# A change to a kernel

A Trainium2 kernel in raw Bass. Each change is traced through the code before it is run; then its result is given, and at the end why.

## The inputs

From the reference program:

~~~python
kernel_name = 'mk_xattn_ffn_d1_seqx_r4_b0bbc6'
~~~

The reference program's inputs, by name, type and shape:

~~~text
x: float32 [16, 128, 1024]
ctx_4096: float32 [16, 128, 1024]
L0_xattn_Wq: float32 [128, 128]
L0_xattn_bq: float32 [128]
L0_xattn_Wk: float32 [128, 128]
L0_xattn_bk: float32 [128]
L0_xattn_Wv: float32 [128, 128]
L0_xattn_bv: float32 [128]
L0_xattn_Wo: float32 [128, 128]
L0_xattn_bo: float32 [128]
L0_ffn_w1: int32 [22016, 64]
L0_ffn_s1: float32 [44032]
L0_ffn_w2: int32 [22016, 64]
L0_ffn_s2: float32 [44032]
L0_ffn_w3: int32 [22016, 64]
L0_ffn_s3: float32 [44032]
~~~

## The kernel

This version passes the check below. Parts that the changes do not touch are left out, as marked.

~~~python
import concourse.bass as bass
from concourse import mybir
from contextlib import ExitStack
def kernel_body(nc, x, ctx_in, wq, bq, wk, bk, wv, bv, wo, bo, w1, s1, w2, s2, w3, s3, out):
    fp32, fp16, i32 = mybir.dt.float32, mybir.dt.float16, mybir.dt.int32
    ALU, ACT, AX = mybir.AluOpType, mybir.ActivationFunctionType, mybir.AxisListType
    B, D, L = x.shape
    P = 128
    H = 8
    LH = L // H
    HH = H // 2
    HL = HH * LH
    G = 64
    F = w1.shape[0] * 2 * G // L
    NT = -(-F // P)
    LAST = F - (NT - 1) * P
    K = L // P
    T = B * D
    TW = 512
    TS = T // TW
    TOK = TW // P
    YG = TOK * L // 512
    GT = TS * YG
    ROWG = F // G
    MB = L // (2 * P)
    EPS = 1e-5
    SCALE = float(LH) ** -0.5
    XS = 10
# ... lines 29 to 34 stand in the diff
        def sem(name):
            return stack.enter_context(nc.semaphore(name))
        acc = sb("acc", [P, B, L], fp32)
        xT_hi = sb("xT_hi", [P, K, T], fp16)
        xT_lo = sb("xT_lo", [P, K, T], fp16)
        shared = sb("shared", [P, 10 * L], fp32)
        w13_even = sb("w13_even", [P, 4 * L], fp16)
# ... lines 42 to 49 stand in the diff
        wT = sb("wT", [P, 4, P], fp32)
        bq_row = sb("bq_row", [P, P], fp32)
        bk_row = sb("bk_row", [P, P], fp32)
        bv_col = sb("bv_col", [P, 1], fp32)
# ... lines 54 to 59 stand in the diff
        prod = sb("prod", [P, 1], fp32)
        a_scale = sb("a_scale", [P, 1], fp32)
        h_scale = sb("h_scale", [P, 1], fp32)
        y_scale = sb("y_scale", [P, 1], fp32)
# ... lines 64 to 81 left out
        ctx = [part(0, 1), part(1, 1)]
        vbuf = [part(2, 1), part(3, 1)]
        xn, qT, kT, prob, wop, x2 = (part(n, 1) for n in range(4, 10))
        w_nat = part(9, 1)
        h_hi = [part(0, 1, fp16), part(1, 1, fp16)]
        h_lo = [part(2, 1, fp16), part(3, 1, fp16)]
        silu_sb = [part(4, 1)[:, 0:TW], part(4, 1)[:, TW:2 * TW]]
        h32 = [part(5, 1)[:, 0:TW], part(5, 1)[:, TW:2 * TW]]
        w13 = [w13_even[:, :], part(6, 2, fp16)]
        w2T = [part(8, 1, fp16), part(9, 1, fp16)]
        def w13_at(slot, which, half):
            o = (2 * which + half) * L
            return w13[slot][:, o:o + L]
        def w2_at(slot, half, odd):
            return w2T[slot][:, half * L:(half + 1) * L].rearrange("p (m r c) -> p r m c", m=MB, r=2)[:, odd]
# ... lines 97 to 111 stand in the diff
        x_in = [sem("x_in0"), sem("x_in1")]
        c_in = [sem("c_in0"), sem("c_in1")]
        s_bn1, s_mv1, s_ln1, s_rstd1, s_xn = (sem(n) for n in ("s_bn1", "s_mv1", "s_ln1", "s_rstd1", "s_xn"))
        s_bn2, s_mv2, s_ln2, s_rstd2, s_x2 = (sem(n) for n in ("s_bn2", "s_mv2", "s_ln2", "s_rstd2", "s_x2"))
        s_nb1, s_nb2 = sem("s_nb1"), sem("s_nb2")
        s_q, s_k, s_v = sem("s_q"), sem("s_k"), sem("s_v")
        s_qe, s_ke, s_ve = sem("s_qe"), sem("s_ke"), sem("s_ve")
# ... lines 119 to 124 left out
        s_wope = sem("s_wope")
        s_att = sem("s_att")
        s_res = sem("s_res")
        s_xT = sem("s_xT")
        s_xhi, s_xlo = sem("s_xhi"), sem("s_xlo")
        raw_in = [sem("raw_in0"), sem("raw_in1")]
        s_unp = sem("s_unp")
        s_wf, s_whi, s_wlo = sem("s_wf"), sem("s_whi"), sem("s_wlo")
        s_turn = sem("s_turn")
        w_in = [sem("w1_in"), sem("w3_in"), sem("w2_in")]
        s_ab = sem("s_ab")
# ... lines 136 to 141 stand in the diff
                eng.wait_ge(s, count)
        def num(at):
            return 2 * at[0] + at[1]
        def nxt(at):
# ... lines 146 to 185 stand in the diff
                dst = raw[:, slot, :]
                after(sp, s_unp, n - 1)
                if m < 2:
# ... lines 189 to 197 stand in the diff
                else:
# ... lines 199 to 208 stand in the diff
                load_batch((u, 0))
                load_batch((u, 1))
            load_weights((0, 0), 2)
            with sp.Fori(0, (NT - 2) // 2) as u:
# ... lines 213 to 229 stand in the diff
            pool.wait_ge(s_ident, 2)
            for m in (ident, ident16):
                nc.gpsimd.affine_select(out=m[:, :], in_=m[:, :], compare_op=ALU.not_equal, fill=1.0, base=0,
# ... lines 233 to 243 left out
            def rstd_2(at):
                rstd(num(at), s_ln2, ln2, s_rstd2, rstd2, s_nb2, nb2, s_x2)
# ... lines 246 to 252 left out
            def att_step(at, first=False, ahead=True):
                if not first:
                    rstd_2(prv(at))
                scale_prob(at)
                if ahead:
                    rstd_1(nxt(nxt(at)))
            def split(at, m):
# ... lines 260 to 267 stand in the diff
                nc.gpsimd.tensor_tensor(w_nat16[:, slot, 1, :], f, w_nat16[:, slot, 0, :], ALU.subtract).then_inc(s_wlo, 1)
            def h_low(at, t):
                n = TS * num(at) + t
                o = t * TW
# ... lines 272 to 304 stand in the diff
                b = num(at)
                for hf in range(2):
                    act.wait_ge(s_v, 2 * b + hf + 1)
                    after(act, s_att, 2 * (b - 1))
                    nc.scalar.activation(vbuf[at[1]][:, hf * HL:(hf + 1) * HL], v_ps[hf][:, :], ACT.Identity,
                                         bias=bv_col[:, 0:1]).then_inc(s_ve, 1)
            def exps(at):
                b = num(at)
                for h in range(H):
                    hf, o = h // HH, (h % HH) * LH
                    if h % HH == 0:
                        act.wait_ge(s_nmax, 2 * b + hf + 1)
                        after(act, s_wop, 2 * b)
# ... lines 318 to 329 stand in the diff
                    act.wait_ge(s_xT, 2 * b + hf + 1)
                    nc.scalar.activation(xT_hi[:, hf * K // 2:(hf + 1) * K // 2, bass.ds(b * D, D)],
                                         t_ps[hf][:, :].rearrange("p (k s) -> p k s", s=D), ACT.Copy).then_inc(s_xhi, 1)
# ... lines 333 to 339 left out
            def norm_2(at):
                norm(num(at), s_nb2, nb2, rstd2, x2, s_xT, s_x2)
# ... lines 342 to 352 left out
            def weight_slot(at, m):
                n, slot, _ = mat(at, m)
                i = num(at)
                if m < 2:
                    after(act, s_ab, TS * (i - 1))
                    dst = w13[at[1]][:, 2 * m * L:2 * (m + 1) * L]
                else:
                    after(act, s_y, GT * (i - 1))
                    dst = w2T[at[1]]
                act.wait_ge(s_wlo, n + 1)
# ... lines 363 to 384 stand in the diff
            att_step((0, 0), first=True)
            att_step((0, 1))
# ... lines 387 to 428 stand in the diff
                    pe.wait_ge(s_qe, 2 * b + hf + 1)
                    pe.wait_ge(s_ke, 2 * b + hf + 1)
                    after(pe, s_exp, H * (b - 1) + HH * (hf + 1))
                    for h in range(HH):
                        c = cols(hf * HH + h)
                        mm = nc.tensor.matmul(s_ps[hf][:, cols(h)], qT[:, c], kT[:, c], start=True, stop=True)
                    mm.then_inc(s_score, 1)
            def turn_x(at, v_next):
                b = num(at)
                pe.wait_ge(s_x2, b + 1)
                for hf in range(2):
                    if v_next:
                        pe.wait_ge(s_ve, 2 * (b + 2) + hf + 1)
                    else:
                        after(pe, s_xlo, 2 * (b - 1) + hf + 1)
# ... lines 444 to 459 stand in the diff
                    pe.wait_ge(s_ve, 2 * b + hf + 1)
                    if not last:
# ... lines 462 to 477 stand in the diff
                dst = (a_ps, b_ps)[m][t % 2]
                if t == 0 and part_of == 0:
                    pe.wait_ge(w_in[m], 16 * (num(at) + 1))
                if piece == 0:
                    after(pe, s_h, n - 1)
                tok = slice(t * TW, (t + 1) * TW)
                hi, lo = w13_at(at[1], m, 0), w13_at(at[1], m, 1)
# ... lines 485 to 490 left out
            def down(at, t, g):
# ... lines 492 to 494 left out
                if g == 0:
                    pe.wait_ge(s_hlo, TS * num(at) + t + 1)
                after(pe, s_acc, n if t == g == 0 else n - 1)
                tok, odd = cols(t * TOK + g // 2), g % 2
                dst = o_ps[g % 2][:, :].rearrange("p (m c) -> p m c", m=MB)
                hi, lo = h_hi[at[1]], h_lo[at[1]]
# ... lines 501 to 514 stand in the diff
            project((0, 0))
            att_step((0, 0), first=True)
            att_step((0, 1))
# ... lines 518 to 541 stand in the diff
            def stats(b, src, st, mv, ln, s_bn, s_mv, s_ln, scale):
                gate()
                for hf in range(2):
                    nc.vector.bn_stats(st[:, hf, :], src[:, hf * 512:(hf + 1) * 512]).then_inc(s_bn, 1)
# ... lines 546 to 553 left out
            def stats_1(at):
                b = num(at)
                dve.wait_ge(x_in[at[1]], 16 * (at[0] + 1))
                after(dve, s_nb1, b)
                stats(b, x_row(b), stats1, mv1, ln1, s_bn1, s_mv1, s_ln1, 1.0)
            def stats_2(at):
                b = num(at)
                dve.wait_ge(s_res, 2 * (b + 1))
                after(dve, s_nb2, b)
                stats(b, x_row(b), stats2, mv2, ln2, s_bn2, s_mv2, s_ln2, 2.0 ** (-2 * XS))
            def copy_q(at, hf):
                b = num(at)
                dve.wait_ge(s_q, 2 * b + hf + 1)
                bias = bq_row[:, :].unsqueeze(1).to_broadcast([P, HH, P])
                nc.vector.scalar_tensor_tensor(out=qT[:, hf * HL:(hf + 1) * HL].rearrange("p (h o) -> p h o", h=HH),
                                               in0=q_ps[hf][:, :].rearrange("p (h o) -> p h o", h=HH), scalar=SCALE,
                                               in1=bias, op0=ALU.mult, op1=ALU.add).then_inc(s_qe, 1)
            def copy_k(at, hf):
                b = num(at)
                dve.wait_ge(s_k, 2 * b + hf + 1)
                bias = bk_row[:, :].unsqueeze(1).to_broadcast([P, HH, P])
                nc.vector.tensor_tensor(kT[:, hf * HL:(hf + 1) * HL].rearrange("p (h o) -> p h o", h=HH),
                                        k_ps[hf][:, :].rearrange("p (h o) -> p h o", h=HH), bias, ALU.add).then_inc(s_ke, 1)
            def maxes(at):
                b = num(at)
                for hf in range(2):
                    dve.wait_ge(s_score, 2 * b + hf + 1)
                    after(dve, s_exp, H * b)
                    nc.vector.tensor_reduce(nmax[:, hf * HH:(hf + 1) * HH], s_ps[hf][:, :].rearrange("p (h e) -> p h e", h=HH),
                                            AX.X, ALU.max, negate=True).then_inc(s_nmax, 1)
            def invert(at, hf):
                b = num(at)
# ... lines 586 to 598 stand in the diff
                for hf in range(2):
                    dve.wait_ge(s_xhi, 2 * b + hf + 1)
# ... lines 601 to 619 stand in the diff
            def unpack(at, m):
                n, slot, nth = mat(at, m)
                i = num(at)
                dve.wait_ge(raw_in[slot], 32 * (nth + 1))
                after(dve, s_wlo, n - 1)
                if m < 2:
# ... lines 626 to 631 stand in the diff
                    high, high_src = dst[:, :, 0:4:3, :], src[:, :, 0:3:2, :]
                    low, low_src = dst[:, :, 1:3, :], src[:, :, 0:2, :]
                nc.vector.tensor_scalar(high, high_src, 4, None, ALU.arith_shift_right)
                nc.vector.tensor_scalar(low, low_src, 28, 28, ALU.logical_shift_left, ALU.arith_shift_right).then_inc(s_unp, 1)
                f = q_int[:, slot, :].bitcast(fp32)
# ... lines 637 to 643 stand in the diff
                    s = s2_sb[:, :, bass.ds(2 * i, 2)].unsqueeze(3).to_broadcast([P, 2 * MB, 2, G])
                dve.wait_ge(s_unp, n + 1)
                nc.vector.tensor_tensor(w, q, s, ALU.mult).then_inc(s_wf, 1)
            def make_h(at, t):
                n = TS * num(at) + t
                dve.wait_ge(s_silu, n + 1)
                after(dve, s_hlo, n - 1)
                nc.vector.scalar_tensor_tensor(out=h32[t % 2], in0=b_ps[t % 2][:, :], scalar=h_scale[:, 0:1],
                                               in1=silu_sb[t % 2], op0=ALU.mult, op1=ALU.mult).then_inc(s_h, 1)
            def add_y(at, t, g):
                n = GT * num(at) + YG * t + g
                dve.wait_ge(s_y, n + 1)
                a = acc[:, t * TOK + g // 2, :].rearrange("p (m c r) -> p r m c", m=MB, r=2)[:, g % 2]
# ... lines 657 to 680 stand in the diff
            nc.vector.tensor_scalar(pow2[:, :].bitcast(i32), smax_all[:, :].bitcast(i32), 0x7F800000, None,
                                    ALU.bitwise_and).then_inc(s_pow, 1)
            dve.wait_ge(s_pow, 2)
            nc.vector.reciprocal(winv[:, :], pow2[:, :]).then_inc(s_pow, 1)
            dve.wait_ge(s_pow, 3)
            nc.vector.tensor_scalar(a_scale[:, :], pow2[:, 0:1], 2.0 ** -(XS + WS), None, ALU.mult).then_inc(s_pow, 1)
            nc.vector.tensor_scalar(h_scale[:, :], winv[:, 0:1], 2.0 ** -(XS + WS + HSH), None, ALU.mult).then_inc(s_pow, 1)
            nc.vector.tensor_scalar(prod[:, :], pow2[:, 0:1], pow2[:, 1:2], 2.0 ** (HSH - WS), ALU.mult, ALU.mult).then_inc(s_pow, 1)
            dve.wait_ge(s_pow, 6)
# ... lines 690 to 721 stand in the diff
    import numpy as _np
    import concourse.bacc as _bacc
# ... lines 724 to 736 left out
~~~

## The check

Each version is built for the chip and then run in the instruction-level simulator with its race detector on. The run must end, and the outputs must be finite and agree with the reference within bounds. A version can fail by a data race, a semaphore race, a deadlock, NaN or inf, wrong values, a read of memory that it has not written, or a refusal by the build. The simulator fills memory that was never written with NaN and refuses most reads of bytes that still belong to an earlier tile.

## Change 1, to the kernel above

~~~diff
--- before.py
+++ after.py
@@ -29,6 +29,7 @@
     WS = 11
     HSH = 13
     TINY = 2.0 ** -40
+    LAG = YG + 2
     with ExitStack() as stack:
         def sb(name, shape, dt):
             return stack.enter_context(nc.sbuf_tensor(name, shape, dt))
@@ -42,8 +43,9 @@
         raw = sb("raw", [P, 2, 12 * G], i32)
         q_int = sb("q_int", [P, 2, L], i32)
         w_nat16 = sb("w_nat16", [P, 2, 2, L], fp16)
-        s1_sb = sb("s1_sb", [P, NT, 2 * K], fp32)
-        s3_sb = sb("s3_sb", [P, NT, 2 * K], fp32)
+        s1_sb = sb("s1_sb", [P, NT - 1, 2 * K], fp32)
+        s3_sb = sb("s3_sb", [P, NT - 1, 2 * K], fp32)
+        s31_sb = sb("s31_sb", [P, 2 * K], fp32)
         s2_sb = sb("s2_sb", [P, 2 * MB, ROWG + 1], fp32)
         ident = sb("ident", [P, P], fp32)
         ident16 = sb("ident16", [P, P], fp16)
@@ -54,6 +56,7 @@
         bo_col = sb("bo_col", [P, 1], fp32)
         neg_half = sb("neg_half", [P, 1], fp32)
         smax = sb("smax", [P, 3], fp32)
+        smax31 = sb("smax31", [P, 1], fp32)
         smax_all = sb("smax_all", [P, 3], fp32)
         pow2 = sb("pow2", [P, 3], fp32)
         winv = sb("winv", [P, 3], fp32)
@@ -97,15 +100,16 @@
         bank = [stack.enter_context(nc.psum_tensor(f"bank{n}", [P, 512], fp32)) for n in range(8)]
         q_ps, k_ps, v_ps, s_ps = bank[0:2], bank[2:4], bank[4:6], bank[6:8]
         wop_ps, y_ps, t_ps = bank[0:2], bank[2:4], bank[4:6]
-        a_ps, b_ps, o_ps = [bank[0], bank[2]], [bank[1], bank[3]], [bank[4], bank[5]]
-        s_zero = sem("s_zero")
+        a_ps, b_ps, o_ps, end_ps = [bank[0], bank[2]], [bank[1], bank[3]], bank[4:6], bank[6:8]
         s_scales = sem("s_scales")
         s_proj_in = sem("s_proj_in")
+        s_bias_in = sem("s_bias_in")
         s_ident = sem("s_ident")
         s_projT = sem("s_projT")
         s_proj = sem("s_proj")
         s_bias = sem("s_bias")
         s_smax = sem("s_smax")
+        s_smax31 = sem("s_smax31")
         s_smax_all = sem("s_smax_all")
         s_pow = sem("s_pow")
         s_sc = sem("s_sc")
@@ -136,6 +140,8 @@
         s_silu, s_h, s_hhi, s_hlo = sem("s_silu"), sem("s_h"), sem("s_hhi"), sem("s_hlo")
         s_y = sem("s_y")
         s_acc = sem("s_acc")
+        s_y_end = sem("s_y_end")
+        s_acc_end = sem("s_acc_end")
         s_out = sem("s_out")
         def after(eng, s, count):
             if not (type(count) is int and count <= 0):
@@ -146,40 +152,25 @@
             return (at[0], 1) if at[1] == 0 else (at[0] + 1, 0)
         def prv(at):
             return (at[0], 0) if at[1] == 1 else (at[0] - 1, 1)
+        END = ((NT - 1) // 2, 1)
+        def is_end(at):
+            return type(at[0]) is int and at == END
         def mat(at, m):
+            if is_end(at) and m == 2:
+                return 3 * NT - 2, 0, (3 * NT - 2) // 2
             return 3 * num(at) + m, (3 * at[1] + m) % 2, 3 * at[0] + (3 * at[1] + m) // 2
         w1_rows = w1.rearrange("(h c) j -> h c j", c=K)
         w3_rows = w3.rearrange("(h c) j -> h c j", c=K)
         w2_rows = w2.rearrange("(m p r) j -> p m r j", p=P, r=ROWG)
-        tiles = range(NT)
         block = stack.enter_context(nc.Block())
         @block.sync
         def _(sp):
-            with nc.allow_non_contiguous_dma(reason="biases, one value per partition, once"):
-                for n, w in enumerate((wq, wk, wv, wo)):
-                    sp.dma_start(w_nat[:, n * P:(n + 1) * P], w).then_inc(s_proj_in, 16)
-                sp.dma_start(bq_row[:, :], bq.rearrange("(a o) -> a o", a=1).to_broadcast([P, P])).then_inc(s_proj_in, 16)
-                sp.dma_start(bk_row[:, :], bk.rearrange("(a o) -> a o", a=1).to_broadcast([P, P])).then_inc(s_proj_in, 16)
-                sp.dma_start(bv_col[:, :], bv.rearrange("(o a) -> o a", a=1)).then_inc(s_proj_in, 16)
-                sp.dma_start(bo_col[:, :], bo.rearrange("(o a) -> o a", a=1)).then_inc(s_proj_in, 16)
             def load_batch(at):
                 b = num(at)
                 after(sp, s_mv1, b - 1)
                 sp.dma_start(acc[:, bass.ds(b, 1), :], x[bass.ds(b, 1)].rearrange("b s l -> s b l")).then_inc(x_in[at[1]], 16)
                 after(sp, s_v, 2 * (b - 1))
                 sp.dma_start(ctx[at[1]], ctx_in[bass.ds(b, 1)].rearrange("b s l -> s (b l)")).then_inc(c_in[at[1]], 16)
-            load_batch((0, 0))
-            load_batch((0, 1))
-            sp.wait_ge(s_zero, 3)
-            full = (NT - 1) * P
-            with nc.allow_non_contiguous_dma(reason="scales, once"):
-                for s, s_sb in ((s1, s1_sb), (s3, s3_sb)):
-                    rows = s.rearrange("(h g) -> h g", g=2 * K)
-                    sp.dma_start(s_sb[:, 0:NT - 1, :], rows[0:full].rearrange("(i p) g -> p i g", p=P)).then_inc(s_scales, 16)
-                    sp.dma_start(s_sb[0:LAST, NT - 1, :], rows[full:F]).then_inc(s_scales, 16)
-                pairs = s2.rearrange("(m p r k) -> m p r k", p=P, r=2, k=ROWG)
-                for m in range(MB):
-                    sp.dma_start(s2_sb[:, 2 * m:2 * m + 2, 0:ROWG], pairs[m]).then_inc(s_scales, 16)
             def load_weights(at, m):
                 n, slot, _ = mat(at, m)
                 i = num(at)
@@ -189,9 +180,9 @@
                     src = w1_rows if m == 0 else w3_rows
                     d = dst[:, 0:K * G].rearrange("p (c j) -> p c j", c=K)
                     half = K // 2
-                    if type(i) is int and i == NT - 1:
-                        for c in (0, half):
-                            sp.dma_start(d[0:LAST, c:c + half, :], src[i * P:F, c:c + half, :]).then_inc(raw_in[slot], 16)
+                    if is_end(at):
+                        for rows, w in ((d[0:LAST], w3_rows), (d[LAST:P], w1_rows)):
+                            sp.dma_start(rows, w[i * P:F]).then_inc(raw_in[slot], 16)
                     else:
                         for c in (0, half):
                             sp.dma_start(d[:, c:c + half, :], src[bass.ds(i * P, P), c:c + half, :]).then_inc(raw_in[slot], 16)
@@ -199,10 +190,12 @@
                     d = dst.rearrange("p (m r j) -> p m r j", m=MB, r=3)
                     first = ROWG // 2 + i
                     sp.dma_start(d[:, :, 0:1, :], w2_rows[:, :, bass.ds(i, 1), :]).then_inc(raw_in[slot], 16)
-                    if type(i) is int and i == NT - 1:
+                    if is_end(at):
                         sp.dma_start(d[:, :, 1:2, :], w2_rows[:, :, first:first + 1, :]).then_inc(raw_in[slot], 16)
                     else:
                         sp.dma_start(d[:, :, 1:3, :], w2_rows[:, :, bass.ds(first, 2), :]).then_inc(raw_in[slot], 16)
+            load_batch((0, 0))
+            load_batch((0, 1))
             load_weights((0, 0), 0)
             load_weights((0, 0), 1)
             with sp.Fori(1, B // 2) as u:
@@ -213,17 +206,14 @@
                 for at in ((u, 1), (u + 1, 0)):
                     for m in range(3):
                         load_weights(at, m)
-            for m in range(3):
-                load_weights(((NT - 1) // 2, 1), m)
+            load_weights(END, 0)
+            load_weights(END, 2)
             with sp.Fori(0, B) as b:
-                sp.wait_ge(s_acc, GT * (NT - 1) + 2 * (b + 1))
+                sp.wait_ge(s_acc_end, 2 * (b + 1))
                 sp.dma_start(out[bass.ds(b, 1)].rearrange("b s l -> s b l"), acc[:, bass.ds(b, 1), :]).then_inc(s_out, 16)
             sp.wait_ge(s_out, 16 * B)
         @block.gpsimd
         def _(pool):
-            nc.gpsimd.memset(s1_sb[:, :, :], 0.0).then_inc(s_zero, 1)
-            nc.gpsimd.memset(s3_sb[:, :, :], 0.0).then_inc(s_zero, 1)
-            nc.gpsimd.memset(s2_sb[:, :, :], 0.0).then_inc(s_zero, 1)
             nc.gpsimd.memset(neg_half[:, :], -0.5)
             nc.gpsimd.memset(ident16[:, :], 0.0).then_inc(s_ident, 1)
             nc.gpsimd.memset(ident[:, :], 0.0).then_inc(s_ident, 1)
@@ -260,8 +250,8 @@
                 n, slot, _ = mat(at, m)
                 f = q_int[:, slot, :].bitcast(fp32)
                 pool.wait_ge(s_wf, n + 1)
-                before = (m + 1) % 3
-                after(pool, w_in[before], 16 * (num(at) + 1 if m == 2 else num(at)))
+                before, tile = ((m + 1) % 3, num(at) + m // 2) if not is_end(at) or m < 2 else (2, num(at))
+                after(pool, w_in[before], 16 * tile)
                 gate()
                 nc.gpsimd.tensor_scalar(w_nat16[:, slot, 0, :], f, 1.0, 1.0, ALU.mult, ALU.mult).then_inc(s_whi, 1)
                 pool.wait_ge(s_whi, n + 1)
@@ -272,33 +262,39 @@
                 pool.wait_ge(s_hhi, n + 1)
                 nc.gpsimd.tensor_tensor(h_lo[at[1]][:, o:o + TW], h32[t % 2], h_hi[at[1]][:, o:o + TW],
                                         ALU.subtract).then_inc(s_hlo, 1)
-            def ffn_step(at, ahead=True):
+            def ffn_step(at):
                 for t in range(TS):
-                    if ahead and t < 3:
+                    if t < 3 and not (t == 1 and is_end(nxt(at))):
                         split(nxt(at), t)
                     h_low(at, t)
             rstd_1((0, 0))
-            pool.wait_ge(s_smax, 3)
-            nc.gpsimd.partition_all_reduce(smax_all[:, :], smax[:, :], P, bass.bass_isa.ReduceOp.max).then_inc(s_smax_all, 1)
             rstd_1((0, 1))
             att_step((0, 0), first=True)
+            pool.wait_ge(s_smax, 5)
+            nc.gpsimd.partition_all_reduce(smax_all[:, :], smax[:, :], P, bass.bass_isa.ReduceOp.max).then_inc(s_smax_all, 1)
             att_step((0, 1))
+            split((0, 0), 0)
+            split((0, 0), 1)
             with pool.Fori(1, B // 2 - 1) as u:
                 att_step((u, 0))
                 att_step((u, 1))
-            split((0, 0), 0)
-            att_step((B // 2 - 1, 0), ahead=False)
-            split((0, 0), 1)
-            att_step((B // 2 - 1, 1), ahead=False)
-            rstd_2((B // 2 - 1, 1))
+            last = B // 2 - 1
+            att_step((last, 0), ahead=False)
+            att_step((last, 1), ahead=False)
+            rstd_2((last, 1))
+            h_low((0, 0), 0)
             split((0, 0), 2)
-            ffn_step((0, 0))
+            h_low((0, 0), 1)
+            split((0, 1), 0)
+            h_low((0, 0), 2)
+            split((0, 1), 1)
+            h_low((0, 0), 3)
+            split((0, 1), 2)
             ffn_step((0, 1))
             with pool.Fori(1, NT // 2 - 1) as u:
                 ffn_step((u, 0))
                 ffn_step((u, 1))
             ffn_step((NT // 2 - 1, 0))
-            ffn_step(((NT - 1) // 2, 1), ahead=False)
         @block.scalar
         def _(act):
             def copy_v(at):
@@ -318,12 +314,12 @@
                         after(act, s_rinv, 2 * b)
                     nc.scalar.activation(prob[:, h * LH:(h + 1) * LH], s_ps[hf][:, o:o + LH], ACT.Exp,
                                          bias=nmax[:, h:h + 1], accum_out=rsum[:, h:h + 1]).then_inc(s_exp, 1)
-            def copy_wop(at):
+            def copy_wop(at, ps=wop_ps):
                 b = num(at)
                 for hf in range(2):
                     act.wait_ge(s_wop, 2 * b + hf + 1)
                     after(act, s_att, 2 * b)
-                    nc.scalar.activation(wop[:, hf * HL:(hf + 1) * HL], wop_ps[hf][:, :], ACT.Copy).then_inc(s_wope, 1)
+                    nc.scalar.activation(wop[:, hf * HL:(hf + 1) * HL], ps[hf][:, :], ACT.Copy).then_inc(s_wope, 1)
             def x_high(at):
                 b = num(at)
                 for hf in range(2):
@@ -363,22 +359,47 @@
                 nc.scalar.sem_inc(s_turn, 1)
                 act.dma_start(dst.rearrange("p (c r) -> p c r", r=P), w_nat16[:, slot, :, :].rearrange("p h l -> p (h l)"),
                               transpose=True).then_inc(w_in[m], 16)
-            def ffn_step(at, ahead=True):
+            def silu(at, t):
+                n = TS * num(at) + t
+                act.wait_ge(s_ab, n + 1)
+                after(act, s_h, n - 1)
+                if is_end(at):
+                    nc.scalar.activation(silu_sb[t % 2][0:LAST], a_ps[t % 2][LAST:P, :], ACT.Silu,
+                                         scale=a_scale[LAST:P, 0:1]).then_inc(s_silu, 1)
+                else:
+                    nc.scalar.activation(silu_sb[t % 2], a_ps[t % 2][:, :], ACT.Silu, scale=a_scale[:, 0:1]).then_inc(s_silu, 1)
+            def h_high(at, t):
+                rows = slice(0, LAST if is_end(at) else P)
+                act.wait_ge(s_h, TS * num(at) + t + 1)
+                after(act, s_y, GT * (num(at) - 1))
+                nc.scalar.activation(h_hi[at[1]][rows, t * TW:(t + 1) * TW], h32[t % 2][rows], ACT.Copy).then_inc(s_hhi, 1)
+            def ffn_step(at):
                 for t in range(TS):
-                    n = TS * num(at) + t
-                    act.wait_ge(s_ab, n + 1)
-                    nc.scalar.activation(silu_sb[t % 2], a_ps[t % 2][:, :], ACT.Silu, scale=a_scale[:, 0:1]).then_inc(s_silu, 1)
+                    silu(at, t)
                     if t == 0:
                         weight_slot(at, 2)
-                    elif t < 3 and ahead:
+                    elif t < 3 and not is_end(at) and not (t == 2 and is_end(nxt(at))):
                         weight_slot(nxt(at), t - 1)
-                    act.wait_ge(s_h, n + 1)
-                    after(act, s_y, GT * (num(at) - 1))
-                    nc.scalar.activation(h_hi[at[1]][:, t * TW:(t + 1) * TW], h32[t % 2], ACT.Copy).then_inc(s_hhi, 1)
+                    h_high(at, t)
+            with nc.allow_non_contiguous_dma(reason="biases and scales, once"):
+                for n, w in enumerate((wq, wk, wv, wo)):
+                    act.dma_start(w_nat[:, n * P:(n + 1) * P], w).then_inc(s_proj_in, 16)
+                act.dma_start(bq_row[:, :], bq.rearrange("(a o) -> a o", a=1).to_broadcast([P, P])).then_inc(s_bias_in, 16)
+                act.dma_start(bk_row[:, :], bk.rearrange("(a o) -> a o", a=1).to_broadcast([P, P])).then_inc(s_bias_in, 16)
+                act.dma_start(bv_col[:, :], bv.rearrange("(o a) -> o a", a=1)).then_inc(s_bias_in, 16)
+                act.dma_start(bo_col[:, :], bo.rearrange("(o a) -> o a", a=1)).then_inc(s_bias_in, 16)
+                full = (NT - 1) * P
+                for s, s_sb, half in ((s1, s1_sb, slice(LAST, P)), (s3, s3_sb, slice(0, LAST))):
+                    rows = s.rearrange("(h g) -> h g", g=2 * K)
+                    act.dma_start(s_sb[:, :, :], rows[0:full].rearrange("(i p) g -> p i g", p=P)).then_inc(s_scales, 16)
+                    act.dma_start(s31_sb[half, :], rows[full:F]).then_inc(s_scales, 16)
+                pairs = s2.rearrange("(m p r k) -> m p r k", p=P, r=2, k=ROWG)
+                for m in range(MB):
+                    act.dma_start(s2_sb[:, 2 * m:2 * m + 2, 0:ROWG], pairs[m]).then_inc(s_scales, 16)
             act.wait_ge(s_projT, 4)
             for n in range(4):
                 nc.scalar.activation(wT[:, n, :], bank[6][:, n * P:(n + 1) * P], ACT.Copy).then_inc(s_proj, 1)
-            act.wait_ge(s_proj_in, 16 * 8)
+            act.wait_ge(s_bias_in, 16 * 4)
             norm_1((0, 0))
             copy_v((0, 0))
             norm_1((0, 1))
@@ -387,42 +408,57 @@
             with act.Fori(1, B // 2 - 1) as u:
                 att_step((u, 0))
                 att_step((u, 1))
-            att_step((B // 2 - 1, 0), ahead=False)
-            att_step((B // 2 - 1, 1), last=True, ahead=False)
-            norm_2((B // 2 - 1, 1))
-            x_high((B // 2 - 1, 1))
+            last = B // 2 - 1
             weight_slot((0, 0), 0)
             weight_slot((0, 0), 1)
+            att_step((last, 0), ahead=False)
+            exps((last, 1))
+            norm_2((last, 0))
+            copy_wop((last, 1), ps=bank[2:4])
+            x_high((last, 0))
             act.wait_ge(s_pow, 8)
-            ffn_step((0, 0))
+            silu((0, 0), 0)
+            h_high((0, 0), 0)
+            norm_2((last, 1))
+            silu((0, 0), 1)
+            x_high((last, 1))
+            h_high((0, 0), 1)
+            act.wait_ge(s_att, 2 * B)
+            weight_slot((0, 0), 2)
+            silu((0, 0), 2)
+            weight_slot((0, 1), 0)
+            h_high((0, 0), 2)
+            weight_slot((0, 1), 1)
+            silu((0, 0), 3)
+            h_high((0, 0), 3)
             ffn_step((0, 1))
             with act.Fori(1, NT // 2 - 1) as u:
                 ffn_step((u, 0))
                 ffn_step((u, 1))
             ffn_step((NT // 2 - 1, 0))
-            ffn_step(((NT - 1) // 2, 1), ahead=False)
+            ffn_step(END)
         @block.tensor
         def _(pe):
             def cols(n, w=P):
                 return slice(n * w, (n + 1) * w)
             def project(at):
                 b = num(at)
+                pe.wait_ge(c_in[at[1]], 16 * (at[0] + 1))
+                for hf in range(2):
+                    after(pe, s_res, 2 * (b - 2) + hf + 1)
+                    for h in range(HH):
+                        mm = nc.tensor.matmul(k_ps[hf][:, cols(h)], ctx[at[1]][:, cols(hf * HH + h)], wT[:, 1, :], start=True, stop=True)
+                    mm.then_inc(s_k, 1)
+                for hf in range(2):
+                    after(pe, s_ve, 2 * (b - 1) + hf + 1)
+                    after(pe, s_xlo, 2 * (b - 3) + hf + 1)
+                    nc.tensor.matmul(v_ps[hf][:, :], wT[:, 2, :], ctx[at[1]][:, cols(hf, HL)], start=True, stop=True).then_inc(s_v, 1)
                 pe.wait_ge(s_xn, b + 1)
-                pe.wait_ge(c_in[at[1]], 16 * (at[0] + 1))
                 for hf in range(2):
                     after(pe, s_wope, 2 * (b - 2) + hf + 1)
                     for h in range(HH):
                         mm = nc.tensor.matmul(q_ps[hf][:, cols(h)], xn[:, cols(hf * HH + h)], wT[:, 0, :], start=True, stop=True)
                     mm.then_inc(s_q, 1)
-                for hf in range(2):
-                    after(pe, s_res, 2 * (b - 2) + hf + 1)
-                    for h in range(HH):
-                        mm = nc.tensor.matmul(k_ps[hf][:, cols(h)], ctx[at[1]][:, cols(hf * HH + h)], wT[:, 1, :], start=True, stop=True)
-                    mm.then_inc(s_k, 1)
-                for hf in range(2):
-                    after(pe, s_ve, 2 * (b - 1) + hf + 1)
-                    after(pe, s_xlo, 2 * (b - 3) + hf + 1)
-                    nc.tensor.matmul(v_ps[hf][:, :], wT[:, 2, :], ctx[at[1]][:, cols(hf, HL)], start=True, stop=True).then_inc(s_v, 1)
             def scores(at):
                 b = num(at)
                 for hf in range(2):
@@ -444,16 +480,16 @@
                     for k in range(K // 2):
                         mm = nc.tensor.transpose(t_ps[hf][:, cols(k)], x2[:, cols(hf * K // 2 + k)], ident[:, :])
                     mm.then_inc(s_xT, 1)
-            def wo_prob(at, last):
+            def wo_prob(at, last, ps=wop_ps):
                 b = num(at)
                 for hf in range(2):
                     pe.wait_ge(s_prob, 2 * b + hf + 1)
                     if not last:
                         pe.wait_ge(s_qe, 2 * (b + 1) + hf + 1)
                     for h in range(HH):
-                        mm = nc.tensor.matmul(wop_ps[hf][:, cols(h)], prob[:, cols(hf * HH + h)], wT[:, 3, :], start=True, stop=True)
+                        mm = nc.tensor.matmul(ps[hf][:, cols(h)], prob[:, cols(hf * HH + h)], wT[:, 3, :], start=True, stop=True)
                     mm.then_inc(s_wop, 1)
-            def attend(at, last):
+            def attend(at, last, ps=y_ps):
                 b = num(at)
                 for hf in range(2):
                     pe.wait_ge(s_wope, 2 * b + hf + 1)
@@ -462,16 +498,15 @@
                         pe.wait_ge(s_ke, 2 * (b + 1) + hf + 1)
                     for h in range(HH):
                         c = cols(hf * HH + h)
-                        mm = nc.tensor.matmul(y_ps[hf][:, cols(h)], wop[:, c], vbuf[at[1]][:, c], start=True, stop=True)
+                        mm = nc.tensor.matmul(ps[hf][:, cols(h)], wop[:, c], vbuf[at[1]][:, c], start=True, stop=True)
                     mm.then_inc(s_att, 1)
-            def att_step(at, first=False, last=False):
+            def att_step(at, first=False):
                 scores(at)
-                if not last:
-                    project(nxt(at))
+                project(nxt(at))
                 if not first:
-                    turn_x(prv(at), v_next=not last)
-                wo_prob(at, last)
-                attend(at, last)
+                    turn_x(prv(at), v_next=True)
+                wo_prob(at, last=False)
+                attend(at, last=False)
             def gate_up(at, t, piece):
                 n = TS * num(at) + t
                 m, part_of = piece // 4, piece % 4
@@ -501,14 +536,39 @@
                 nc.tensor.matmul(dst, hi[:, tok], w2_at(at[1], 0, odd), start=True, stop=False)
                 nc.tensor.matmul(dst, hi[:, tok], w2_at(at[1], 1, odd), start=False, stop=False)
                 nc.tensor.matmul(dst, lo[:, tok], w2_at(at[1], 0, odd), start=False, stop=True).then_inc(s_y, 1)
-            def ffn_step(at, first=False):
+            def gate_up_end(t, k):
+                if t == 0 and k == 0:
+                    pe.wait_ge(w_in[0], 16 * NT)
+                if k == 0:
+                    pe.wait_ge(s_h, TS * (NT - 1) + t - 1)
+                tok = slice(t * TW, (t + 1) * TW)
+                hi, lo = w13_at(1, 0, 0)[:, cols(k)], w13_at(1, 0, 1)[:, cols(k)]
+                dst = a_ps[t % 2][:, :]
+                nc.tensor.matmul(dst, hi, xT_hi[:, k, tok], start=(k == 0), stop=False)
+                nc.tensor.matmul(dst, hi, xT_lo[:, k, tok], start=False, stop=False)
+                mm = nc.tensor.matmul(dst, lo, xT_hi[:, k, tok], start=False, stop=(k == K - 1))
+                if k == K - 1:
+                    mm.then_inc(s_ab, 1)
+            def down_end(n):
+                if n == 0:
+                    pe.wait_ge(w_in[2], 16 * NT)
+                if n % YG == 0:
+                    pe.wait_ge(s_hlo, TS * (NT - 1) + n // YG + 1)
+                after(pe, s_acc_end, n - 1)
+                tok, odd = cols(n // 2), n % 2
+                dst = end_ps[n % 2][:, :].rearrange("p (m c) -> p m c", m=MB)
+                nc.tensor.matmul(dst, h_hi[1][:, tok], w2_at(1, 0, odd), start=True, stop=False)
+                nc.tensor.matmul(dst, h_hi[1][0:LAST, tok], w2_at(1, 1, odd)[0:LAST], start=False, stop=True).then_inc(s_y_end, 1)
+            def ffn_step(at):
                 for t in range(TS):
                     for piece in range(8):
                         gate_up(at, t, piece)
-                        if not first:
-                            down(prv(at), t, piece)
+                        down(prv(at), t, piece)
+            def gate_up_all(at, t):
+                for piece in range(8):
+                    gate_up(at, t, piece)
             pe.wait_ge(s_ident, 4)
-            pe.wait_ge(s_proj_in, 16 * 8)
+            pe.wait_ge(s_proj_in, 16 * 4)
             for n in range(4):
                 nc.tensor.transpose(bank[6][:, cols(n)], w_nat[:, cols(n)], ident[:, :]).then_inc(s_projT, 1)
             pe.wait_ge(s_proj, 4)
@@ -518,24 +578,35 @@
             with pe.Fori(1, B // 2 - 1) as u:
                 att_step((u, 0))
                 att_step((u, 1))
-            att_step((B // 2 - 1, 0))
-            att_step((B // 2 - 1, 1), last=True)
-            turn_x((B // 2 - 1, 1), v_next=False)
+            last = B // 2 - 1
+            att_step((last, 0))
+            scores((last, 1))
+            pe.wait_ge(s_wope, 2 * (B - 1))
+            pe.wait_ge(s_xlo, 2 * TOK)
+            gate_up_all((0, 0), 0)
+            pe.wait_ge(s_res, 2 * (B - 1))
+            wo_prob((last, 1), last=True, ps=bank[2:4])
+            turn_x((last, 0), v_next=False)
+            attend((last, 1), last=True, ps=bank[6:8])
+            gate_up_all((0, 0), 1)
+            turn_x((last, 1), v_next=False)
+            gate_up_all((0, 0), 2)
             pe.wait_ge(s_xlo, 2 * B)
-            ffn_step((0, 0), first=True)
+            gate_up_all((0, 0), 3)
             ffn_step((0, 1))
             with pe.Fori(1, NT // 2 - 1) as u:
                 ffn_step((u, 0))
                 ffn_step((u, 1))
             ffn_step((NT // 2 - 1, 0))
-            end = ((NT - 1) // 2, 1)
-            ffn_step(end)
-            for t in range(TS):
-                for g in range(YG):
-                    down(end, t, g)
+            for n in range(GT + LAG):
+                if n < GT:
+                    gate_up_end(n // YG, n % YG)
+                    down(prv(END), n // YG, n % YG)
+                if n >= LAG:
+                    down_end(n - LAG)
         @block.vector
         def _(dve):
-            dve.wait_ge(s_proj_in, 16 * 8)
+            dve.wait_ge(s_bias_in, 16 * 4)
             nc.vector.tensor_scalar(bq_row[:, :], bq_row[:, :], SCALE, None, ALU.mult).then_inc(s_bias, 1)
             def gate():
                 nc.vector.memset(gate_dve[:, :], 0.0)
@@ -586,13 +657,13 @@
                 dve.wait_ge(s_exp, H * b + HH * (hf + 1))
                 after(dve, s_prob, 2 * b)
                 nc.vector.reciprocal(rinv[:, hf * HH:(hf + 1) * HH], rsum[:, hf * HH:(hf + 1) * HH]).then_inc(s_rinv, 1)
-            def residual(at):
+            def residual(at, ps=y_ps):
                 b = num(at)
                 for hf in range(2):
                     dve.wait_ge(s_att, 2 * b + hf + 1)
                     after(dve, s_xn, b + 1)
                     xs = x_row(b)[:, hf * HL:(hf + 1) * HL]
-                    nc.vector.scalar_tensor_tensor(out=xs, in0=y_ps[hf][:, :], scalar=bo_col[:, 0:1], in1=xs,
+                    nc.vector.scalar_tensor_tensor(out=xs, in0=ps[hf][:, :], scalar=bo_col[:, 0:1], in1=xs,
                                                    op0=ALU.add, op1=ALU.add).then_inc(s_res, 1)
             def x_low(at):
                 b = num(at)
@@ -601,19 +672,17 @@
                     ks = slice(hf * K // 2, (hf + 1) * K // 2)
                     nc.vector.tensor_tensor(xT_lo[:, ks, bass.ds(b * D, D)], t_ps[hf][:, :].rearrange("p (k s) -> p k s", s=D),
                                             xT_hi[:, ks, bass.ds(b * D, D)], ALU.subtract).then_inc(s_xlo, 1)
-            def att_step(at, first=False, last=False, ahead=True):
+            def att_step(at, first=False, ahead=True):
                 maxes(at)
                 if not first:
                     stats_2(prv(at))
                 for hf in range(2):
                     invert(at, hf)
-                    if not last:
-                        copy_q(nxt(at), hf)
-                for hf in range(2):
-                    if not last:
-                        copy_k(nxt(at), hf)
+                    copy_k(nxt(at), hf)
                 if ahead:
                     stats_1(nxt(nxt(at)))
+                for hf in range(2):
+                    copy_q(nxt(at), hf)
                 if not first:
                     x_low(prv(at))
                 residual(at)
@@ -626,6 +695,11 @@
                     src = raw[:, slot, 0:K * G].rearrange("p (c j) -> p c j", c=K)
                     dst = q_int[:, slot, :].rearrange("p (c e j) -> p c e j", c=K, e=2)
                     high, low, high_src, low_src = dst[:, :, 0, :], dst[:, :, 1, :], src, src
+                elif is_end(at):
+                    src = raw[:, slot, :].rearrange("p (m r j) -> p m r j", m=MB, r=3)
+                    dst = q_int[:, slot, :].rearrange("p (m e j) -> p m e j", m=MB, e=4)
+                    high, high_src = dst[:, :, 0:2, :], src[:, :, 0:1, :].to_broadcast([P, MB, 2, G])
+                    low, low_src = dst[:, :, 2:4, :], src[:, :, 1:2, :].to_broadcast([P, MB, 2, G])
                 else:
                     src = raw[:, slot, :].rearrange("p (m r j) -> p m r j", m=MB, r=3)
                     dst = q_int[:, slot, :].rearrange("p (m e j) -> p m e j", m=MB, e=4)
@@ -637,7 +711,8 @@
                 if m < 2:
                     q = q_int[:, slot, :].rearrange("p (g j) -> p g j", j=G)
                     w = f.rearrange("p (g j) -> p g j", j=G)
-                    s = (s1_sb, s3_sb)[m][:, bass.ds(i, 1), :].rearrange("p a g -> p (a g)").unsqueeze(2).to_broadcast([P, 2 * K, G])
+                    s = s31_sb[:, :] if is_end(at) else (s1_sb, s3_sb)[m][:, bass.ds(i, 1), :].rearrange("p a g -> p (a g)")
+                    s = s.unsqueeze(2).to_broadcast([P, 2 * K, G])
                 else:
                     q = q_int[:, slot, :].rearrange("p (r g j) -> p r g j", r=2 * MB, j=G)
                     w = f.rearrange("p (r g j) -> p r g j", r=2 * MB, j=G)
@@ -657,24 +732,46 @@
                 y = o_ps[g % 2][:, :].rearrange("p (m c) -> p m c", m=MB)
                 nc.vector.scalar_tensor_tensor(out=a, in0=y, scalar=y_scale[:, 0:1], in1=a,
                                                op0=ALU.mult, op1=ALU.add).then_inc(s_acc, 1)
-            def ffn_step(at, first=False, ahead=True):
+            def make_h_end(t):
+                n = TS * (NT - 1) + t
+                dve.wait_ge(s_silu, n + 1)
+                dve.wait_ge(s_hlo, n - 1)
+                nc.vector.scalar_tensor_tensor(out=h32[t % 2][0:LAST], in0=a_ps[t % 2][0:LAST, :], scalar=h_scale[0:LAST, 0:1],
+                                               in1=silu_sb[t % 2][0:LAST], op0=ALU.mult, op1=ALU.mult).then_inc(s_h, 1)
+            def h_low_end(t):
+                tok = slice(t * TW, (t + 1) * TW)
+                dve.wait_ge(s_hhi, TS * (NT - 1) + t + 1)
+                nc.vector.tensor_tensor(h_hi[1][LAST:P, tok], h32[t % 2][0:LAST], h_hi[1][0:LAST, tok],
+                                        ALU.subtract).then_inc(s_hlo, 1)
+            def add_y_end(n):
+                dve.wait_ge(s_y_end, n + 1)
+                a = acc[:, n // 2, :].rearrange("p (m c r) -> p r m c", m=MB, r=2)[:, n % 2]
+                y = end_ps[n % 2][:, :].rearrange("p (m c) -> p m c", m=MB)
+                nc.vector.scalar_tensor_tensor(out=a, in0=y, scalar=y_scale[:, 0:1], in1=a,
+                                               op0=ALU.mult, op1=ALU.add).then_inc(s_acc_end, 1)
+            def ffn_step(at):
                 for t in range(TS):
-                    if ahead and t < 3:
+                    if t < 3 and not (t == 1 and is_end(nxt(at))):
                         unpack(nxt(at), t)
-                    if not first:
-                        for g in range(YG):
-                            add_y(prv(at), t, g)
+                    for g in range(YG):
+                        add_y(prv(at), t, g)
                     make_h(at, t)
             stats_1((0, 0))
             for hf in range(2):
+                copy_k((0, 0), hf)
+            for hf in range(2):
                 copy_q((0, 0), hf)
-            for hf in range(2):
-                copy_k((0, 0), hf)
+            stats_1((0, 1))
+            att_step((0, 0), first=True)
             dve.wait_ge(s_scales, 16 * (4 + MB))
-            for n, s_sb in enumerate((s1_sb, s3_sb, s2_sb)):
-                nc.vector.tensor_reduce(smax[:, n:n + 1], s_sb[:, :, :], AX.XY, ALU.max,
-                                        apply_absolute_value=True).then_inc(s_smax, 1)
-            stats_1((0, 1))
+            for n, s_sb in enumerate((s1_sb[:, :, :], s3_sb[:, :, :], s2_sb[:, :, 0:ROWG])):
+                nc.vector.tensor_reduce(smax[:, n:n + 1], s_sb, AX.XY, ALU.max, apply_absolute_value=True).then_inc(s_smax, 1)
+            nc.vector.tensor_reduce(smax31[:, :], s31_sb[:, :], AX.X, ALU.max, apply_absolute_value=True).then_inc(s_smax31, 1)
+            dve.wait_ge(s_smax31, 1)
+            dve.wait_ge(s_smax, 3)
+            for n, rows in ((0, slice(LAST, P)), (1, slice(0, LAST))):
+                nc.vector.tensor_tensor(smax[rows, n:n + 1], smax[rows, n:n + 1], smax31[rows, :], ALU.max).then_inc(s_smax, 1)
+            att_step((0, 1))
             dve.wait_ge(s_smax_all, 1)
             nc.vector.tensor_scalar(smax_all[:, :], smax_all[:, :], TINY, None, ALU.max).then_inc(s_pow, 1)
             dve.wait_ge(s_pow, 1)
@@ -690,32 +787,50 @@
             nc.vector.tensor_scalar(y_scale[:, :], prod[:, :], pow2[:, 2:3], None, ALU.mult).then_inc(s_pow, 1)
             nc.vector.tensor_scalar(winv[:, :], winv[:, :], 2.0 ** WS, None, ALU.mult).then_inc(s_pow, 1)
             dve.wait_ge(s_pow, 8)
-            for n, s_sb in enumerate((s1_sb, s3_sb, s2_sb)):
-                nc.vector.tensor_scalar(s_sb[:, :, :], s_sb[:, :, :], winv[:, n:n + 1], None, ALU.mult).then_inc(s_sc, 1)
-            att_step((0, 0), first=True)
-            att_step((0, 1))
+            every = slice(0, P)
+            for s_sb, rows, n in ((s1_sb[:, :, :], every, 0), (s3_sb[:, :, :], every, 1), (s2_sb[:, :, 0:ROWG], every, 2),
+                                  (s31_sb[0:LAST, :], slice(0, LAST), 1), (s31_sb[LAST:P, :], slice(LAST, P), 0)):
+                nc.vector.tensor_scalar(s_sb, s_sb, winv[rows, n:n + 1], None, ALU.mult).then_inc(s_sc, 1)
+            dve.wait_ge(s_sc, 5)
+            nc.vector.tensor_copy(s2_sb[:, :, ROWG:ROWG + 1], s2_sb[:, :, ROWG - 1:ROWG]).then_inc(s_sc, 1)
+            unpack((0, 0), 0)
+            unpack((0, 0), 1)
             with dve.Fori(1, B // 2 - 1) as u:
                 att_step((u, 0))
                 att_step((u, 1))
-            dve.wait_ge(s_sc, 3)
-            unpack((0, 0), 0)
-            att_step((B // 2 - 1, 0), ahead=False)
-            unpack((0, 0), 1)
-            att_step((B // 2 - 1, 1), last=True, ahead=False)
-            stats_2((B // 2 - 1, 1))
-            x_low((B // 2 - 1, 1))
+            last = B // 2 - 1
+            att_step((last, 0), ahead=False)
+            maxes((last, 1))
+            stats_2((last, 0))
+            invert((last, 1), 0)
+            invert((last, 1), 1)
+            dve.wait_ge(s_sc, 6)
             unpack((0, 0), 2)
-            ffn_step((0, 0), first=True)
+            x_low((last, 0))
+            residual((last, 1), ps=bank[6:8])
+            stats_2((last, 1))
+            make_h((0, 0), 0)
+            make_h((0, 0), 1)
+            x_low((last, 1))
+            unpack((0, 1), 0)
+            make_h((0, 0), 2)
+            unpack((0, 1), 1)
+            make_h((0, 0), 3)
+            unpack((0, 1), 2)
             ffn_step((0, 1))
             with dve.Fori(1, NT // 2 - 1) as u:
                 ffn_step((u, 0))
                 ffn_step((u, 1))
             ffn_step((NT // 2 - 1, 0))
-            end = ((NT - 1) // 2, 1)
-            ffn_step(end, ahead=False)
-            for t in range(TS):
-                for g in range(YG):
-                    add_y(end, t, g)
+            for n in range(GT + LAG):
+                if n < GT:
+                    add_y(prv(END), n // YG, n % YG)
+                if n % YG == 0 and 0 < n <= GT:
+                    h_low_end(n // YG - 1)
+                if n >= LAG:
+                    add_y_end(n - LAG)
+                if n % YG == YG - 1 and n < GT:
+                    make_h_end(n // YG)
 _INS = ['x', 'ctx_4096', 'L0_xattn_Wq', 'L0_xattn_bq', 'L0_xattn_Wk', 'L0_xattn_bk', 'L0_xattn_Wv', 'L0_xattn_bv',
         'L0_xattn_Wo', 'L0_xattn_bo', 'L0_ffn_w1', 'L0_ffn_s1', 'L0_ffn_w2', 'L0_ffn_s2', 'L0_ffn_w3', 'L0_ffn_s3']
 def kernel(**inputs):
~~~

### Trace

1. The hunks in order.
- `LAG = YG + 2` is new. `s1_sb`/`s3_sb` lose a tile, and `s31_sb` and `smax31` are new.
- Banks: `end_ps` = banks 6 and 7. Semaphores added: `s_bias_in`, `s_smax31`, `s_y_end`, `s_acc_end`. `s_zero` goes, with its three memsets.
- `END`, `is_end` and `mat`: the last tile has only m=0 and m=2.
- sync: setup DMAs leave; END loads mix w3 and w1 rows; the output waits `s_acc_end`.
- gpsimd: `split` tests, all-reduce moved, h_low of END removed.
- scalar: setup DMAs, `silu`, `h_high`, first FFN tile mixed into the last attention steps.
- tensor: `project` reordered, `ps=` operands, `gate_up_end`, `down_end`.
- vector: END unpack, `make_h_end`, `h_low_end`, `add_y_end`, scales reordered.

2. Sizes. The slicing implies L=1024, K=8, MB=4, and the four-slice FFN schedule implies TS=4, so B=16, YG=8, GT=32, LAG=10. `END` needs an even NT. The row formula `first = ROWG // 2 + i` fits ROWG=43, F=2752, NT=22, LAST=64 (an inference), giving END=(10,1), num 21. The SBUF change is small.

3. END weight numbering. m=0 gives n=63, slot 1, nth 31; m=2 gives n=64, slot 0, nth 32. Each load adds 32 to `raw_in`. Split 63 needs transpose 61, which is `w_in[1]` at 16*21; split 64 needs 62, and `before, tile` gives `w_in[2]` at 16*21. `w_in[0]` and `w_in[2]` end at 16*22, as `gate_up_end` and `down_end` ask. Closed.

4. END data. Partitions 0:64 hold w3 and 64:128 hold w1; `s31_sb` has s3 and s1 in the same halves. The gate is therefore in `a_ps[64:128]` and the up product in `a_ps[0:64]`, which are the slices that `silu` and `make_h_end` take. For w2, row 21 high and row 42 low are duplicated, so the hi weights meet h hi in rows 0:64 and h lo in 64:128. The second matmul adds hi times lo weights on 64 rows. The pad scale column 43 is written by `tensor_copy(s2_sb[:, :, ROWG:ROWG + 1], ...)` after `s_sc` 5, and `unpack((0, 0), 2)` waits 6. Both SBUF inputs of `h_low_end` start at partition 0, so the Trainium skill's warning on two SBUF inputs in different quadrants does not apply. Closed.

5. Maxima. Both halves of `s31_sb` are loaded before `s_scales` reaches 16*8. The two merges wait `s_smax` 3 and `s_smax31` 1, and the all-reduce waits 5. The scale writes are complete at `s_sc` 5, before the first unpack. Closed.

6. Early FFN and PSUM. `gate_up_all((0, 0), 0)` writes banks 0 and 1 after `s_wope` 30, so wop of batch 14 has been copied. It reads tokens of batches 0 to 3 after `s_xlo` 8. Slices t=1 and t=2 reach batch 11, and `turn_x((last, 0))` has waited `s_xlo` 28, which covers batch 13. t=3 waits 32. `wo_prob` into banks 2 and 3 follows `s_res` 30. `attend` into banks 6 and 7 follows the exps through `s_prob`. Closed.

7. Early FFN and shared SBUF. `silu_sb` covers xn and `h32` covers qT; both follow `scores((last, 1))` through `s_ab`. `w2T[0]` covers wop and `w13[1]` covers kT and prob; the ACT wait `act.wait_ge(s_att, 2 * B)` precedes both transposes. Closed.

8. Does the early order hang? PE: scores 15, gate-up 0, wo_prob 15, turn 14, attend 15, gate-up 1, turn 15. ACT: exps 15, norm 14, copy wop 15, x_high 14, silu 0, h_high 0, norm 15, silu 1, x_high 15. DVE: x_low 14, residual 15, stats 15, make_h 0 and 1, x_low 15. Each item needs only earlier ones. GpSimd alternates `h_low` with splits, in the order in which ACT takes them. No cycle.

9. END pipeline liveness. DVE at n=7 runs `make_h_end(0)`, and at n=8 `h_low_end(0)`. PE reaches `down_end(0)` at n=10, where `s_hlo` 85 is asked. `add_y_end` on the same acc bytes follows `add_y` by ten trips; PE's `s_acc` waits in `down` and its `s_acc_end` waits in `down_end` order the two. No hang.

10. Who increments `s_hlo`? For tiles 0 to 20 GpSimd does, in `h_low`, 84 times. For END DVE does, in `h_low_end`: `dve.wait_ge(s_hhi, TS * (NT - 1) + t + 1)` then `.then_inc(s_hlo, 1)`. Is GpSimd's 84th increment, `h_low((10, 0), 3)`, ordered before DVE's first?
- `make_h_end(0)` has n=84 and waits `s_hlo` 83. That covers tile 20, t=2, but not t=3.
- `h_low_end(0)` waits `s_hhi` 85. ACT's `h_high(END, 0)` waits `s_h` 85 (from `make_h_end(0)`) and `s_y` 640.
- ACT before it runs `weight_slot(END, 2)`, which waits `s_wlo` 65. GpSimd makes that in `split(END, 2)` at its t=2, before `h_low` of t=2 and t=3.
- `add_y` up to n=8 waits `s_y` through PE `down(prv(END), 1, 0)`, which waits `s_hlo` 82.
- PE's `gate_up_end(1, 0)` waits only `s_h` 84, which `make_h` of tile 20, t=3 gives, not `h_low`.
None of these waits covers the 84th GpSimd increment.

11. What can follow? With `s_hlo` at 83 and GpSimd still inside `h_low((10, 0), 3)`, DVE's increment can bring it to 84. PE's `down((10, 0), 3, 0)` waits `s_hlo` 4*20+3+1 = 84, and so does `make_h_end(1)` with n-1 = 84. By its count alone, either wait could then be met by the wrong engine's increment. If so, `make_h_end(1)` would overwrite `h32[1]` while GpSimd reads it, and PE could read `h_lo[0]` unfinished. The likely timing has GpSimd finish several trips earlier, so values would probably be right.

12. Other shared counters. `s_acc` and `s_acc_end` are separate, as are `s_y` and `s_y_end`. `s_hhi`, `s_h` and `s_silu` keep one engine each. Output DMAs wait `s_acc_end` 2*(b+1), and the two increments for batch b are in order on DVE. Only `s_hlo` changes hands.

13. Weighing. The layout, END numbering, bank reuse and early overlap close. GpSimd's 84th increment of `s_hlo` and DVE's first lack an ordering, whatever the timing. Any data race on `h32[1]` would be a consequence of an ambiguous count, and DVE's first increment comes before both waits for 84. The forecast is a semaphore race on `s_hlo` at the start of the END tile; the remaining doubt is whether the detector demands this order when the actual timing is benign.

Verdict before the run: it fails with a semaphore race (chance of passing: 22 in 100).

### Result

The version passed the check.

## Why change 1 passed

A near version failed with a data race:

~~~text
RaceCondition: Single-core race (core 0)
WRITE(shared) without proper synchronization with prior op READ(shared) which is Pool instruction #387, but this WRITE is only synchronized with Pool instructions through #383.
Prior Instruction I-564 :  PL TensorTensor wait:S[s_hhi]>=83 out=[dt.float16@shared_set+5120:[[20480, 128], [1, 512]]] in=[dt.float32@shared_set+5120:[[10240, 128], [1, 512]], dt.float16@shared_set+1024:[[20480, 128], [1, 512]]] op=AluOpType.subtract  update:S[s_hlo]++1
[cut]
~~~

From that version to this one:

~~~diff
--- before.py
+++ after.py
@@ -736,4 +736,5 @@
                 n = TS * (NT - 1) + t
                 dve.wait_ge(s_silu, n + 1)
+                dve.wait_ge(s_hlo, n - 1)
                 nc.vector.scalar_tensor_tensor(out=h32[t % 2][0:LAST], in0=a_ps[t % 2][0:LAST, :], scalar=h_scale[0:LAST, 0:1],
                                                in1=silu_sb[t % 2][0:LAST], op0=ALU.mult, op1=ALU.mult).then_inc(s_h, 1)
~~~

The place most likely to break is the reuse of `h32` at the hand-over to the END tile. `make_h_end(0)` writes `h32[0][0:LAST]`, which Pool's `h_low` of the tile before reads at t=2. The line that holds it is `dve.wait_ge(s_hlo, n - 1)`. With n=84 it asks for 83, and up to that point only Pool has incremented `s_hlo`, so 83 means that this read is complete.

The near version lacks exactly this line. Its message names the Pool subtract that waits `s_hhi` 83, which is n=82, t=2. It calls the later write synchronized only through Pool #383, against the read at #387. The writer is not printed, but the one differing line stands in `make_h_end`, and its first write to `h32[0]` after that read is `make_h_end(0)`. The deciding rule, an overwrite must be synchronized with the earlier read, comes from the message.

For `make_h_end(1)` the same line asks for 84. Pool's 84th increment and the one in `h_low_end(0)` are not ordered by any printed wait, but PE's `down_end(0)` waits `s_hlo` 85 at n=10 and DVE's `add_y_end(0)` waits for its `s_y_end` at n=10, so both increments are known before this wait. The detector did not object. DVE reaches that wait only at trip 15, after `add_y_end(0)` at trip 10. A late Pool would hold PE at `down_end(0)`, and with it DVE at `add_y_end(0)`.

The trace in hindsight. The forecast went wrong at steps 11 and 13. Step 10 traces the counts correctly: `make_h_end(0)` waits 83, and the 84th Pool increment has no wait before `h_low_end(0)`. Step 11 also says that Pool likely finishes several trips earlier. Step 13 then took the two unordered increments for a fault, "whatever the timing", and left out the wait for 85 in `down_end(0)`, which step 9 had read.

The printed DVE loop showed the order: `h_low_end(0)` comes at n=8, `add_y_end(0)`, which waits for PE's `down_end(0)`, at n=10, and `make_h_end(1)` at n=15. Step 10 read the wait of 83 as the one that falls short of t=3. It did not credit it as the line that protects `h32[0]`, the certain reuse. The two waits for 84 that the trace named come behind `down_end(0)`'s wait for 85 in the passing version.

To carry over. When a second engine takes over a counter and a two-slot buffer from the first, check the first reuse of each slot against the old engine's last increments, and before calling a count ambiguous look for an earlier wait for the full count, also one passed on through a third engine.
